# A change to a kernel

A Trainium2 kernel in raw Bass. Each change is traced through the code before it is run; then its result is given, and at the end why.

## The inputs

From the reference program:

~~~python
kernel_name = 'mk_adaln_d1_jaxref_r8_f4a0f6'
~~~

The reference program's inputs, by name, type and shape:

~~~text
L0_attn_x: float32 [2, 1024, 256]
L0_attn_Wq: float32 [256, 2048]
L0_attn_bq: float32 [2048]
L0_attn_Wk: float32 [256, 2048]
L0_attn_bk: float32 [2048]
L0_attn_Wv: float32 [256, 2048]
L0_attn_bv: float32 [2048]
L0_attn_Wo: float32 [2048, 256]
L0_attn_bo: float32 [256]
L0_ffn_wq_gate: int32 [704, 256]
L0_ffn_s_gate: float32 [704]
L0_ffn_wq_up: int32 [704, 256]
L0_ffn_s_up: float32 [704]
L0_ffn_wq_down: int32 [256, 704]
L0_ffn_s_down: float32 [256]
L0_c: float32 [2, 256]
L0_wmod: float32 [256, 1536]
~~~

## The kernel

This version passes the check below. Parts that the changes do not touch are left out, as marked.

~~~python
from contextlib import ExitStack
import numpy as np
import concourse.bass as bass
from concourse import mybir
F32 = mybir.dt.float32
F32R = mybir.dt.float32r
BF16 = mybir.dt.bfloat16
I32 = mybir.dt.int32
ALU = mybir.AluOpType
ACT = mybir.ActivationFunctionType
AX = mybir.AxisListType.X
P = 128
BATCH, SEQ, DIM = 2, 1024, 256
HEADS, DH = 16, 128
INNER = HEADS * DH
HID = 704
TOK = BATCH * SEQ
KT = DIM // P
NQ = SEQ // P
NTT = TOK // P
CH = 512
NCH = TOK // CH
HM = (HID + P - 1) // P
HLAST = HID - (HM - 1) * P
# ... lines 25 to 29 left out
SCALE = DH ** -0.5
# ... lines 31 to 33 left out
COL_BQ, COL_BK, COL_BV = 0, HEADS, 2 * HEADS
COL_C = 3 * HEADS
COL_SG = COL_C + BATCH * KT
COL_SU = COL_SG + HM
COL_SD = COL_SU + HM
NCOLS = COL_SD + KT
SROWS = NCOLS - COL_SG
MOD_SA, MOD_CA, MOD_SB, MOD_CB, MOD_GA, MOD_GB = (KT * j for j in range(6))
LATE_PAIRS = [(which, p) for p in range(HM // 2) for which in range(2)]
DOWN_PAIRS = HM // 2
GU = 8
# ... lines 45 to 52 stand in the diff
P_AT = [0, 1, 9, 11, 0, 3, 9, 13]
P_BLOCKS = 18
T_GROUPS = [(t + 4) // 4 for t in ORDER]
T_FIRST = [sum(T_GROUPS[:s]) for s in range(NQ)]
T_UNIT = sum(T_GROUPS)
ALL_UNITS = PAIRS * UNITS
WQ, WK, WV, WO = range(4)
TENSOR_PLAN = """make:K0+ make:Q0+ scores:0 turn:6.0- turn:7.0- scores:1 scores:2 turn:7.1- make:P0- turn:0.0
        make:P1- scores:3 turn:1.0 make:W00- make:K1+ scores:4 turn:1.1 make:W01- turn:2.0 make:Q1+
        make:W10- scores:5 turn:3.0 make:W11- turn:3.1 make:V0 turn:4.0 scores:6 make:V1 turn:5.0 scores:7
        turn:5.1"""
SCALAR_PLAN = """out:K0+ exp:7- turn:6.0- exp:0 split:V out:Q0+ turn:7.0- turn:7.1- high:P0- turn:0.0 exp:1 exp:2
        high:P1- high:K0+ high:Q0+ turn:1.0 out:K1+ turn:1.1 split:K exp:3 turn:2.0 exp:4 out:Q1+ turn:3.0
        split:Q exp:5 turn:3.1 turn:4.0 high:V0 high:K1+ high:V1 turn:5.0 exp:6 split:O turn:5.1 high:Q1+"""
VECTOR_PLAN = """max:0 turn:6.0- turn:7.0- turn:7.1- max:1 low:P0- add:K0+ max:2 turn:0.0 add:Q0+ low:P1- max:3
        sum:W00- turn:1.0 max:4 sum:W01- turn:1.1 turn:2.0 sum:W10- max:5 turn:3.0 sum:W11- add:K1+ turn:3.1
        turn:4.0 max:6 low:V0 add:Q1+ low:V1 max:7 turn:5.0 turn:5.1"""
POOL_PLAN = """rotate:K0+ split:V rotate:Q0+ low:K0+ low:Q0+ rotate:K1+ split:K rotate:Q1+ split:Q low:K1+ low:Q1+
        split:O"""
PLANS_0 = {
    TENSOR_PLAN: """make:P0- make:P1- mods:1 scores:0 xn:4 make:K0+ xn:5 scores:1 make:Q0+ xn:6 xn:7 scores:2 scores:3
        make:B0 turn:0.0 turn:1.0 make:B1 scores:4 turn:1.1 make:K1+ turn:2.0 scores:5 make:Q1+ turn:3.0 turn:3.1 make:V0
        turn:4.0 scores:6 make:V1 turn:5.0 scores:7 turn:5.1""",
    SCALAR_PLAN: """exp:0 out:K0+ xout:4 xout:5 exp:1 out:Q0+ xout:6 xout:7 exp:2 turn:0.0 exp:3 turn:1.0 high:K0+ high:Q0+
        turn:1.1 exp:4 out:K1+ turn:2.0 turn:3.0 exp:5 turn:3.1 out:Q1+ turn:4.0 high:V0 high:K1+ high:V1 turn:5.0 exp:6 split:O turn:5.1 high:Q1+""",
    VECTOR_PLAN: """max:0 max:1 xlow:4 xlow:5 max:2 max:3 add:K0+ xlow:6 xlow:7 turn:0.0 sum:B0 turn:1.0 add:Q0+ sum:B1
        turn:1.1 max:4 gates:0 turn:2.0 max:5 turn:3.0 add:K1+ turn:3.1
        turn:4.0 max:6 low:V0 low:V1 add:Q1+ max:7 turn:5.0 turn:5.1""",
    POOL_PLAN: """rotate:K0+ rotate:Q0+ low:K0+ low:Q0+ rotate:K1+ rotate:Q1+ low:K1+ low:Q1+ bias:0 split:O"""}
PLANS_30 = {
    TENSOR_PLAN: """make:K0+ make:Q0+ scores:0 turn:6.0- turn:7.0- scores:1 scores:2 turn:7.1- make:P0- turn:0.0
        make:P1- scores:3 turn:1.0 make:W00- make:K1+ scores:4 turn:1.1 make:W01- turn:2.0 make:Q1+
        make:W10- scores:5 turn:3.0 make:W11- make:L0 turn:3.1 make:L1 turn:4.0 scores:6 make:L2 make:L3 turn:5.0 scores:7
        make:L4 turn:5.1 make:L5""",
    SCALAR_PLAN: """out:K0+ exp:7- turn:6.0- exp:0 out:Q0+ turn:7.0- turn:7.1- float:3 high:P0- turn:0.0 exp:1 exp:2
        high:P1- high:K0+ high:Q0+ turn:1.0 out:K1+ turn:1.1 exp:3 turn:2.0 exp:4 out:Q1+ turn:3.0
        exp:5 turn:3.1 out:L0 turn:4.0 out:L1 high:K1+ out:L2 turn:5.0 out:L3 exp:6 turn:5.1 out:L4 high:Q1+ out:L5""",
    VECTOR_PLAN: """largest:0 max:0 turn:6.0- turn:7.0- turn:7.1- max:1 low:P0- add:K0+ max:2 turn:0.0 add:Q0+ largest:1
        low:P1- max:3 sum:W00- turn:1.0 max:4 sum:W01- turn:1.1 turn:2.0 sum:W10- max:5 turn:3.0 sum:W11- add:K1+ turn:3.1
        turn:4.0 max:6 largest:2 add:Q1+ max:7 turn:5.0 turn:5.1"""}
# ... lines 93 to 112 stand in the diff
        exp:5 turn:3.1 turn:4.0 high:V0 high:K1+ high:V1 turn:5.0 exp:6 turn:5.1 high:Q1+"""}
def unit_plan(plan, u):
    out = []
    last = {0: PLANS_0, ALL_UNITS - 3: UNIT_29, ALL_UNITS - 2: PLANS_30, ALL_UNITS - 1: PLANS_31, ALL_UNITS: ENDING}
# ... lines 117 to 123 stand in the diff
            if v % UNITS == (0 if which == WO else 2) and n < PAIRS and v < ALL_UNITS:
                out.append((what, which, n))
        elif name[0] in "LDXB":
            kind = {"L": "late", "D": "down", "X": "width", "B": "bias"}[name[0]]
            out.append((what, v, (kind, int(name[1:] or 0))))
        elif what in ("float", "largest", "moments", "newton", "normal", "ffn", "silu", "gu", "xn", "xout", "xlow",
                      "gates", "bias", "gated", "xn2", "h2out", "silu_table", "mods"):
            out.append((what, v, (int(name),)))
        elif name[0] in "KQ":
            if 1 <= v < ALL_UNITS:
                out.append((what, v, ("qk", v, int(name[0] == "K"), int(name[1]))))
            elif v == ALL_UNITS and what in ("make", "out") and name[1] == "0":
# ... lines 136 to 152 left out
BEFORE_LOOP = FIRST_QK + FIRST_V + [piece for what, _, piece in unit_plan(TENSOR_PLAN, 0) if what == "make"]
PIECES = FIRST_QK + FIRST_V + [piece for u in range(ALL_UNITS + 1) for what, _, piece in unit_plan(TENSOR_PLAN, u)
                               if what == "make"]
PIECE_AT = {piece: n for n, piece in enumerate(PIECES)}
RANK = {piece: sum(other[0] == piece[0] for other in PIECES[:n]) for piece, n in PIECE_AT.items()}
PER_PASS = {"qk": 4 * UNITS, "v": 2 * UNITS, "pv": 2 * UNITS, "wo": 4 * UNITS, "gate": 0, "bias": 0, "late": 0, "down": 0, "width": 0}
PIECES_PER_PASS = sum(PER_PASS.values())
class Span:
    def __init__(self, first, last, i=None):
        self.i = i
        self.units = range(first, last) if i is None else range(first + UNITS, last + UNITS)
    def work(self, plan):
        return [x for u in self.units for x in unit_plan(plan, u)]
    def count(self, n, per_round):
        return n if self.i is None else self.i * per_round + (n - per_round)
    def pieces(self, piece):
        return self.count(PIECE_AT[piece] + 1, PIECES_PER_PASS)
    def rank(self, piece, more=0):
        return self.count(RANK[piece] + more, PER_PASS[piece[0]])
# ... lines 172 to 176 left out
    def tiles(self, u, step):
        return self.count(u * NQ + step, TILES)
    def passes(self, n):
        return self.count(n, 1)
    def groups(self, u, step, more=0):
        return self.count(u * T_UNIT + T_FIRST[step] + more, UNITS * T_UNIT)
def unit_batch(u):
    return u // 2 % BATCH
def build(nc, x, wq, bq, wk, bk, wv, bv, wo, bo, wq_gate, s_gate, wq_up, s_up, wq_down, s_down, c, wmod,
          cos, sin, out):
    with ExitStack() as ctx:
        def sem(name):
            return ctx.enter_context(nc.semaphore(name))
        base = (nc.sbuf_base + 31) // 32 * 32
        KB = 1024
        A_HTH, A_HTL, A_Y = 0, 16 * KB, 32 * KB
        A_QK, A_V, A_PT = 48 * KB, 80 * KB, 112 * KB
        A_W, A_ROPE, A_RAW, A_P, A_SMALL = 148 * KB, 172 * KB, 188 * KB, 194 * KB, 194 * KB + 512 * P_BLOCKS
# ... lines 195 to 231 left out
        mod = small("mod", [P, 6 * KT, BATCH], F32)
# ... lines 233 to 239 left out
        newton = small("newton", [P, NTT], F32)
# ... lines 241 to 247 left out
        h32 = at("h32", A_PT + 28 * KB, [P, 4, CH], F32)
# ... lines 249 to 266 left out
        def late_parts(which, first, size):
# ... lines 268 to 270 left out
            parts = [(wg_full[1][:, :, first:first + main], wg_hi[:, :, HM * P + first:HM * P + first + main], 0, main)]
            if main < size:
                parts.append((wg_full[0][:, :, HID:HM * P], wg_hi[:, :, HID:HM * P], main, size))
            return parts
# ... lines 275 to 281 left out
        gu_hi = at("gu_hi", A_PT, [P, GU, CH], F32R)
        gu_lo = at("gu_lo", A_PT + 2 * KB * GU, [P, GU, CH], F32R)
        gated = at("gated", A_ROPE + 11 * KB, [P, DIM], F32)
# ... lines 285 to 294 left out
        ps_t = ctx.enter_context(nc.psum_tensor("ps_t", [P, 2, CH], F32))
        ps_r = ctx.enter_context(nc.psum_tensor("ps_r", [P, 2, CH], F32))
# ... lines 297 to 303 left out
        x_ready = [sem(f"x_ready{n}") for n in range(NCH)]
# ... lines 305 to 308 left out
        wo_all_ready = sem("wo_all_ready")
        cols_turned = sem("cols_turned")
        cols_ready = sem("cols_ready")
        tanh_ready = sem("tanh_ready")
        silu_ready = sem("silu_ready")
        mod_made = sem("mod_made")
        mod_ready = sem("mod_ready")
        var_ready = sem("var_ready")
        root_ready = sem("root_ready")
        xn_ready = sem("xn_ready")
# ... lines 319 to 324 stand in the diff
        dve_chain = sem("dve_chain")
        gain_ready = sem("gain_ready")
        w_hi_ready = [sem(f"{x}_hi_ready") for x in ("wq", "wk", "wv", "wo")]
        w_ready = [sem(f"{x}_ready") for x in ("wq", "wk", "wv", "wo")]
        scores_ready = sem("scores_ready")
        max_ready = sem("max_ready")
        exp_ready = sem("exp_ready")
        turned = sem("turned")
        pT_hi_ready = sem("pT_hi_ready")
        pT_ready = sem("pT_ready")
# ... lines 335 to 354 left out
        x2_in_ready = [sem(f"x2_in_ready{n}") for n in range(NCH)]
# ... lines 356 to 370 left out
        gu_hi_ready = sem("gu_hi_ready")
        gu_split = sem("gu_split")
        down_made = sem("down_made")
# ... lines 374 to 387 left out
        GROUPS4 = TOK // CH * KT
# ... lines 389 to 398 left out
        def gu_at(n, size):
            return gu[n % GU_F32 // 2][0:size, n % 2, :]
# ... lines 401 to 412 left out
        def _(sp):
            def load_w(j, n):
                if j == WO:
                    src = wo_t[:, bass.ds(n * 2, 2), :]
                else:
                    src = w_t[j][:, :, bass.ds(n * 2 * DH, 2 * DH)]
                sp.dma_start(w_buffers[j][0], src).then_inc(raw_ready[j], 16)
# ... lines 420 to 428 left out
            for n, src in enumerate((bq, bk, bv)):
                sp.dma_start(b_rows[n * HEADS:n * HEADS + HEADS, :], src.rearrange("(h d) -> h d", d=DH))\
# ... lines 431 to 443 left out
            for src, r0 in ((s_gate, 0), (s_up, HM)):
                sp.dma_start(s_rows[r0:r0 + HM - 1, :], src[0:(HM - 1) * P].rearrange("(m p) -> m p", p=P))\
                    .then_inc(s_rows_ready, 16)
                sp.dma_start(s_rows[r0 + HM - 1:r0 + HM, 0:HLAST],
                             src[(HM - 1) * P:HID].rearrange("(a p) -> a p", a=1)).then_inc(s_rows_ready, 16)
            sp.dma_start(s_rows[2 * HM:SROWS, :], s_down.rearrange("(k p) -> k p", p=P)).then_inc(s_rows_ready, 16)
            def swap_halves(ps, piece):
                q = RANK[piece] % 2
                src, dst = rope_buffers(piece)
                sp.wait_ge(straight_ready, ps.rank(piece, 1))
                half = DH // 2
                for a, b in ((0, half), (half, 0)):
                    sp.dma_start(dst[a:a + half, q, :], src[b:b + half, q, :])\
                        .then_inc(first_swapped[RANK[piece]] if piece in FIRST_QK else swapped_ready[q], 16)
            def run(ps):
                for u in ps.units:
                    n = u // UNITS + 1
                    qk = [piece for what, _, piece in unit_plan(TENSOR_PLAN, u) if what == "make" and piece[0] == "qk"]
# ... lines 462 to 481 left out
            for n, src in enumerate((wq_gate, wq_up)):
                sp.dma_start(int_main[n][:, :, :], src[0:4 * P, :].rearrange("(m p) d -> p m d", p=P))\
                    .then_inc(ints_ready[n], 16)
                sp.dma_start(int_rest[:, n, 0, :], src[4 * P:5 * P, :]).then_inc(ints_ready[2], 16)
                sp.dma_start(int_rest[0:HLAST, n, 1, :], src[5 * P:HID, :]).then_inc(ints_ready[2], 16)
# ... lines 487 to 506 left out
        def _(pool):
# ... lines 508 to 516 left out
            def w_low(j, n):
                raw, hi, lo = w_buffers[j]
                pool.wait_ge(w_hi_ready[j], n + 1)
                pool.tensor_tensor(lo, raw, hi.bitcast(F32), ALU.subtract).then_inc(w_ready[j], 1)
            def rotate(ps, piece):
                q, chunk = RANK[piece] % 2, piece[3]
                pool.wait_ge(swapped_ready[q], ps.count((RANK[piece] - 4) // 2 * 32 + 32, PER_PASS["qk"] // 2 * 32))
                cs = slice(chunk * CH, chunk * CH + CH)
                pool.tensor_tensor(swapped[:, q, :], swapped[:, q, :], sin_sb[:, cs], ALU.mult)
                pool.tensor_tensor(straight[:, q, :], straight[:, q, :], cos_sb[:, cs], ALU.mult).then_inc(rotated, 1)
            def qk_low(ps, piece):
# ... lines 528 to 532 left out
                pool.tensor_tensor(lo, rope_buffers(piece)[0][:, RANK[piece] % 2, :], hi.bitcast(F32), ALU.subtract)\
# ... lines 534 to 538 left out
            for n, piece in enumerate(FIRST_QK):
                buf = rope_buffers(piece)[1][:, n % 2, :]
                pool.wait_ge(first_swapped[n], 32)
                pool.tensor_tensor(buf, buf, sin_sb[:, piece[3] * CH:piece[3] * CH + CH], ALU.mult).then_inc(rotated, 1)
            def run(ps):
                for what, x, piece in ps.work(POOL_PLAN):
                    if what == "rotate":
                        rotate(ps, piece)
                    elif what == "low":
                        qk_low(ps, piece)
                    elif what == "bias":
# ... lines 550 to 557 left out
            def gate_rows(n):
                part = (slice(None), slice(4 * n, 4 * n + 4), slice(None))
                pool.tensor_tensor(y[part], y[part], g_row[0][:, n // 2, None, :].broadcast_to([P, 4, DIM]), ALU.mult)\
                    .then_inc(pool_chain, 1)
            def add_rows(n, chain):
# ... lines 563 to 565 left out
                pool.tensor_tensor(x2[part], x2[part], y[part], ALU.add).then_inc(x2_ready, 1)
            def gate_wo():
                hi, lo = wo_hi[:, 1, :], wo_lo[:, 1, :]
                pool.wait_ge(piece_made, PIECE_AT[("wo", ALL_UNITS - 3, 1, 1)] + 1)
                pool.tensor_tensor(gated[:, :], hi.bitcast(F32), lo.bitcast(F32), ALU.add).then_inc(pool_chain, 1)
                pool.wait_ge(pool_chain, 5)
                pool.tensor_tensor(gated[:, :], gated[:, :], g_row[0][:, 1, :], ALU.mult).then_inc(gated_ready, 1)
            def gate_wo_low():
                pool.wait_ge(gated_hi_ready, 1)
                pool.tensor_tensor(wo_lo[:, 1, :], gated[:, :], wo_hi[:, 1, :].bitcast(F32), ALU.subtract).then_inc(wo_gated, 1)
# ... lines 576 to 587 left out
                ins.then_inc(late_ready, 1)
            def down_high(n):
                pool.wait_ge(down_full, n + 1)
                pool.tensor_copy(wd_hi[:, 2 * n:2 * n + 2, :], wd_full[:, 2 * n:2 * n + 2, :]).then_inc(down_ready, 1)
            def h2_low(n):
                pool.wait_ge(h2_hi_ready, n + 1)
                part = (slice(None), n % KT, slice(n // KT * CH, n // KT * CH + CH))
                pool.tensor_tensor(hT_lo[part], h2_at(n), hT_hi[part].bitcast(F32), ALU.subtract).then_inc(h2_ready, 1)
            for n in range(len(LATE_PAIRS)):
                late_high(n)
# ... lines 598 to 606 stand in the diff
            add_rows(3, 7)
            h2_low(0)
            h2_low(1)
            for n in range(NCH * HM):
                size = P if n % HM < FULL else HLAST
                for j in LOW_AT.get(n, ()):
                    h2_low(j)
                if n in PAUSE_AT:
# ... lines 615 to 620 stand in the diff
                pool.tensor_tensor(low, gu_at(n, size), gu_hi[0:size, n % GU, :].bitcast(F32), ALU.subtract)\
                    .then_inc(gu_split, 1)
                if size == HLAST:
                    pool.wait_ge(gu_split, n + 1)
        @block.scalar
        def _(act):
            def w_high(j):
                raw, hi, _ = w_buffers[j]
                nc.scalar.activation(hi, raw, ACT.Copy).then_inc(w_hi_ready[j], 1)
            def qk_out(ps, piece):
# ... lines 631 to 636 left out
                head = ps.count(unit // UNITS * 2 + unit % 2, 2)
                bias = (bq_s if which == 0 else cols[:, COL_BK:COL_BK + HEADS])[:, bass.ds(head, 1)]
                nc.scalar.activation(rope_buffers(piece)[0][:, q, :], ps_r[:, ps.bank(piece), :], ACT.Identity, bias=bias,
                                     scale=SCALE if which == 0 else 1.0).then_inc(straight_ready, 1)
# ... lines 641 to 659 left out
            def col_out(first, size, n, src):
                act.wait_ge(cols_turned, n)
                nc.scalar.activation(cols[:, first:first + size], src[:, 0:size], ACT.Copy).then_inc(cols_ready, 1)
            def mod_out(n, src):
                first, last = ((MOD_SA, MOD_SB), (MOD_SB, MOD_GB + KT))[n]
                nc.scalar.activation(mod[:, first:last, :], src[:, 0:(last - first) * BATCH].rearrange("p (j b) -> p j b", b=BATCH),
# ... lines 666 to 670 left out
            def whiten(t):
                act.wait_ge(shift_ready, 1)
                ins = nc.scalar.activation(xn[:, t, :], x_in[:, t, :], ACT.Identity, bias=shift_x2[:, t:t + 1], scale=rstd[:, t:t + 1])
                if t % 4 == 3:
                    ins.then_inc(xn_ready, 1)
            def roots(n, tiles):
                act.wait_ge(var_ready, n)
                nc.scalar.activation(root[:, tiles], var[:, tiles], ACT.Sqrt).then_inc(root_ready, 1)
            def h_out(n):
                k, b = n % KT, n // KT // 2
                act.wait_ge(xn_turned, n + 1)
# ... lines 682 to 688 stand in the diff
            act.wait_ge(cols_ready, 1)
            nc.scalar.activation(tanh_c[:, :], cols[:, COL_C:COL_SG], ACT.Tanh, scale=0.5).then_inc(tanh_ready, 1)
            roots(1, slice(0, NTT // 2))
            act.wait_ge(mod_made, 1)
            mod_out(0, ps_s[:, 1, :])
            col_out(0, COL_C, 2, ps_s[:, 0, COLS_BANK[1]:SEQ])
            for j in (WK, WQ):
                act.wait_ge(raw_ready[j], 16)
                w_high(j)
            act.wait_ge(gain_ready, 1)
            for n in range(GROUPS4 // 2):
# ... lines 700 to 725 left out
            def turn_out(ps, u, step, j):
                k0, k1 = groups_of(ORDER[step])[j]
                act.wait_ge(turned, ps.groups(u, step, j + 1))
                nc.scalar.activation(
                    turned_at(ORDER[step], k0, k1)(pT_hi),
                    ps_t[:, (T_FIRST[step] + j) % 2, 0:(k1 - k0) * P].rearrange("p (k q) -> p k q", q=P),
                    ACT.Copy).then_inc(pT_hi_ready, 1)
            def exponentials(ps, u, step):
# ... lines 734 to 737 left out
                nc.scalar.activation(probs[:, P_AT[step] * P:(P_AT[step] + t + 1) * P], ps_s[:, step % 2, 0:(t + 1) * P],
                                     ACT.Exp, bias=neg_max[:, t:t + 1], scale=-1.0,
                                     accum_out=row_sum[:, u % 2, t:t + 1]).then_inc(exp_ready, 1)
            def to_float(which):
                act.wait_ge(ints_ready[which], (16, 16, 64, 32)[which])
                if which < 2:
                    ins = nc.scalar.activation(f_main[which][:, :, :], int_main[which][:, :, :], ACT.Copy, bias=-ZERO_POINT)
                elif which == 2:
                    nc.scalar.activation(f_rest[:, :, 0, :], int_rest[:, :, 0, :], ACT.Copy, bias=-ZERO_POINT)
                    ins = nc.scalar.activation(f_rest[0:HLAST, :, 1, :], int_rest[0:HLAST, :, 1, :], ACT.Copy, bias=-ZERO_POINT)
                else:
                    ins = nc.scalar.activation(f_down[:, :, :], int_down[:, :, :], ACT.Copy, bias=-ZERO_POINT)
                ins.then_inc(wf_ready[which], 1)
            def late_out(ps, piece):
                which, first, size = late_span(piece[1])
                act.wait_ge(piece_made, ps.pieces(piece))
                src = ps_r[:, ps.bank(piece), 0:KT * size].rearrange("p (k h) -> p k h", k=KT)
                for full, _, h0, h1 in late_parts(which, first, size):
                    ins = nc.scalar.activation(full, src[:, :, h0:h1], ACT.Copy)
# ... lines 757 to 762 left out
            def normal(t):
                act.wait_ge(rstd2_ready, t // 8 + 1)
                nc.scalar.activation(xn2[t // 4][:, t % 4, :], x2[:, t, :], ACT.Identity, bias=shift_x2[:, t:t + 1],
                                     scale=rstd[:, t:t + 1]).then_inc(xn2_ready, 1)
            def h2_parts(n, src):
                k, b = n % KT, n // KT // 2
                shift, gain = mod[:, MOD_SB + k, b:b + 1], mod[:, MOD_CB + k, b:b + 1]
                nc.scalar.activation(h2_at(n), src, ACT.Identity, bias=shift, scale=gain)
                nc.scalar.activation(hT_hi[:, k, n // KT * CH:n // KT * CH + CH], src, ACT.Identity, bias=shift,
                                     scale=gain).then_inc(h2_hi_ready, 1)
            def h2_out(n):
# ... lines 774 to 776 left out
                h2_parts(n, ps_t[:, n % 2, :])
            def gate_silu(n):
                m = n % HM
                size = P if m < HM - 1 else HLAST
# ... lines 781 to 783 left out
                nc.scalar.activation(silu_g[0:size, n % 2, :], ps_s[0:size, n % 2, 0:CH], ACT.Silu,
                                     scale=cols[0:size, COL_SG + m:COL_SG + m + 1])\
                    .then_inc(silu_g_ready, 1)
            def gu_high(n):
                m = n % HM
                size = P if m < HM - 1 else HLAST
                act.wait_ge(gu_ready, n + 1)
                if n >= GU:
                    act.wait_ge(down_made, (n - GU) // HM * 2 + 2)
                nc.scalar.activation(gu_hi[0:size, n % GU, :], gu_at(n, size), ACT.Copy).then_inc(gu_hi_ready, 1)
            def split_weights(ps, j, n):
                act.wait_ge(raw_ready[j], ps.count(n * 16 + 16, 16))
# ... lines 796 to 800 left out
            def do(ps, what, x, piece):
                if what == "exp":
# ... lines 803 to 821 left out
                elif what == "gated":
                    act.wait_ge(gated_ready, 1)
                    nc.scalar.activation(wo_hi[:, 1, :], gated[:, :], ACT.Copy).then_inc(gated_hi_ready, 1)
# ... lines 825 to 835 left out
            for n in range(HM, NCH * HM):
# ... lines 837 to 844 left out
                for j in TURN_AT.get(n, ()):
                    h2_out(j)
            gu_high(NCH * HM - 1)
        @block.vector
        def _(dve):
# ... lines 850 to 855 left out
            def norm(src, dst, tiles, tile_ready, done):
                moments(src, tiles, tile_ready)
                reciprocal_roots(tiles)
                normalise(src, dst, tiles, done)
            def moments(src, tiles, tile_ready):
                for t in tiles:
                    if t % 4 == 0:
                        tile_ready(t // 4)
                    last = nc.vector.bn_stats(bn[:, t, :], src[:, t, :])
                spreads(last, tiles)
            def spreads(last, tiles):
                link(last)
                for t in tiles:
                    last = nc.vector.bn_aggr(mv[:, t, :], bn[:, t, :])
                link(last)
                part = slice(tiles[0], tiles[-1] + 1)
                nc.vector.tensor_scalar(var[:, part], mv[:, part, 1], EPS, None, ALU.add).then_inc(var_ready, 1)
            def reciprocal_roots(tiles):
# ... lines 874 to 877 left out
                link(nc.vector.tensor_tensor(newton[:, part], rstd[:, part], rstd[:, part], ALU.mult))
                link(nc.vector.tensor_tensor(newton[:, part], newton[:, part], var[:, part], ALU.mult))
                link(nc.vector.tensor_scalar(newton[:, part], newton[:, part], -0.5, 1.5, ALU.mult, ALU.add))
                link(nc.vector.tensor_tensor(rstd[:, part], rstd[:, part], newton[:, part], ALU.mult))
            def normalise(src, dst, tiles, done):
                for t in tiles:
                    ins = nc.vector.tensor_scalar(dst(t), src[:, t, :], mv[:, t, 0:1], rstd[:, t:t + 1],
                                                  ALU.subtract, ALU.mult)
                    if t % 4 == 3:
                        ins.then_inc(done, 1)
            dve.wait_ge(tanh_ready, 1)
            link(nc.vector.scalar_tensor_tensor(silu_c[:, :], tanh_c[:, :], 1.0, cols[:, COL_C:COL_SG], ALU.add, ALU.mult))
            nc.vector.tensor_scalar(silu_c[:, :], silu_c[:, :], 0.5, None, ALU.mult).then_inc(silu_ready, 1)
            norm(x_in, lambda t: xn[:, t, :], range(NTT // 2), lambda n: dve.wait_ge(x_ready[n], 16), xn_ready)
            def gains(n):
                part = (slice(None), slice((MOD_CA, MOD_CB)[n], (MOD_CA, MOD_CB)[n] + KT), slice(None))
                dve.wait_ge(mod_ready, n + 1)
                nc.vector.tensor_scalar(mod[part], mod[part], 1.0, None, ALU.add).then_inc(gain_ready, 1)
# ... lines 896 to 902 stand in the diff
                    .then_inc(hT_ready, 1)
            late = slice(NTT // 2, NTT)
            for n in range(GROUPS4 // 2):
                if n in (0, 2):
                    dve.wait_ge(x_ready[2 + n // 2], 16)
                    for t in range(NTT // 2 + 2 * n, NTT // 2 + 2 * n + 4):
                        last = nc.vector.bn_stats(bn[:, t, :], x_in[:, t, :])
                h_low(n)
            spreads(last, range(NTT // 2, NTT))
            reciprocal_roots(range(NTT // 2, NTT))
            nc.vector.scalar_tensor_tensor(shift_x2[:, late], mv[:, late, 0], -1.0, rstd[:, late], ALU.mult, ALU.mult)\
                .then_inc(shift_ready, 1)
            def qk_add(ps, piece):
# ... lines 916 to 918 left out
                nc.vector.tensor_tensor(here[:, q, :], here[:, q, :], there[:, q, :], ALU.add).then_inc(qk_sum, 1)
            def v_low(ps, piece):
# ... lines 921 to 923 left out
                nc.vector.tensor_tensor(v_lo[part], ps_r[:, ps.bank(piece), :].rearrange("p (t n) -> p t n", t=2),
                                        v_hi[part].bitcast(F32), ALU.subtract).then_inc(v_ready, 1)
            def o_low(ps, piece):
                chunk = piece[2]
                dve.wait_ge(o_hi_ready, ps.rank(piece, 1))
                nc.vector.tensor_tensor(o_lo[:, chunk, :], ps_r[:, ps.bank(piece), :], o_hi[:, chunk, :].bitcast(F32),
                                        ALU.subtract).then_inc(o_ready, 1)
            def cosine(n):
                buf = rope_buffers(FIRST_QK[n])[0][:, n % 2, :]
                dve.wait_ge(first_swapped[n], 32)
                link(nc.vector.tensor_tensor(buf, buf, cos_sb[:, FIRST_QK[n][3] * CH:FIRST_QK[n][3] * CH + CH], ALU.mult))
            def first_low(n):
# ... lines 936 to 938 left out
                nc.vector.tensor_tensor(lo, rope_buffers(FIRST_QK[n])[0][:, n % 2, :], hi.bitcast(F32), ALU.subtract)\
# ... lines 940 to 959 left out
            def bias_row(ps, piece):
# ... lines 961 to 966 left out
                nc.vector.tensor_tensor(y[:, 0, :], ps_r[:, ps.bank(piece), 0:DIM], more, ALU.add)\
                    .then_inc(attn_bias_ready, 1)
            def gate_columns():
                gains(1)
                dve.wait_ge(cols_ready, 3)
                gates, scaled = mod[:, MOD_GA:MOD_GB + KT, :], mod[:, MOD_GB:MOD_GB + KT, :]
                nc.vector.tensor_scalar(sign[:, :, :], gates, 0.0, 2.0, ALU.is_ge, ALU.mult)
                link(nc.vector.scalar_tensor_tensor(magnitude[:, :, :], gates, -1.0, gates, ALU.mult, ALU.max))
                link(nc.vector.tensor_scalar(magnitude[:, :, :], magnitude[:, :, :], 0.25, None, ALU.max))
                link(nc.vector.scalar_tensor_tensor(gates, sign[:, :, :], -1.0, magnitude[:, :, :], ALU.add, ALU.mult))
                nc.vector.tensor_tensor(scaled, scaled, cols[:, COL_SD:COL_SD + KT, None].broadcast_to([P, KT, BATCH]),
                                        ALU.mult).then_inc(gates_ready, 1)
            def turn_low(ps, u, step, j):
                t = ORDER[step]
                k0, k1 = groups_of(t)[j]
                if u * T_UNIT + T_FIRST[step] + j == T_FIRST[1]:
                    dve.wait_ge(hT_ready, GROUPS4)
                dve.wait_ge(pT_hi_ready, ps.groups(u, step, j + 1))
                nc.vector.tensor_tensor(
                    turned_at(t, k0, k1)(pT_lo),
                    ps_t[:, (T_FIRST[step] + j) % 2, 0:(k1 - k0) * P].rearrange("p (k q) -> p k q", q=P),
                    turned_at(t, k0, k1)(pT_hi).bitcast(F32), ALU.subtract).then_inc(pT_ready, 1)
            def wo_add(ps, piece):
# ... lines 990 to 992 left out
                if j == 0:
                    nc.vector.reciprocal(inv_sum[:, u % 2, 4 * chunk:4 * chunk + 4],
                                         row_sum[:, u % 2, 4 * chunk:4 * chunk + 4]).then_inc(inv_ready, 1)
                    dve.wait_ge(inv_ready, ps.count(RANK[piece] // 2 + 1, PER_PASS["wo"] // 2))
# ... lines 997 to 1001 left out
                for s in range(2):
                    t = 4 * chunk + 2 * j + s
                    tt = unit_batch(u) * NQ + t
                    ins = nc.vector.scalar_tensor_tensor(
                        total[:, tt, :], ps_r[:, ps.bank(piece), s * DIM:s * DIM + DIM], inv_sum[:, u % 2, t:t + 1],
                        total[:, tt, :], ALU.mult, ALU.add)
                ins.then_inc(y_added, 1)
            def x2_moments(n):
# ... lines 1010 to 1014 left out
                for t in tiles:
                    last = nc.vector.bn_stats(bn[:, t, :], x2[:, t, :])
                link(last)
                for t in tiles:
                    last = nc.vector.bn_aggr(mv[:, t, :], bn[:, t, :])
                link(last)
                part = slice(tiles[0], tiles[-1] + 1)
                link(nc.vector.tensor_scalar(var[:, part], mv[:, part, 1], EPS, None, ALU.add))
            def x2_roots(n):
# ... lines 1024 to 1026 left out
                link(nc.vector.tensor_scalar(guess[:, part], guess[:, part], -1.0, float(0x5f3759df), ALU.mult, ALU.add))
                for step in range(3):
                    link(nc.vector.scalar_tensor_tensor(newton[:, part], root_of, -0.5, root_of, ALU.mult, ALU.mult))
                    link(nc.vector.tensor_tensor(newton[:, part], newton[:, part], var[:, part], ALU.mult))
                    link(nc.vector.scalar_tensor_tensor(rstd[:, part] if step == 2 else root_of, newton[:, part], 1.5, root_of,
                                                        ALU.add, ALU.mult))
                nc.vector.scalar_tensor_tensor(shift_x2[:, part], mv[:, part, 0], -1.0, rstd[:, part], ALU.mult, ALU.mult)\
                    .then_inc(rstd2_ready, 1)
            def row_max(ps, u, step):
# ... lines 1036 to 1040 left out
                nc.vector.tensor_tensor_reduce(rows, rows, mask_wide[:, SEQ - n_keys:SEQ], -1.0, -MASKED, ALU.add, ALU.min,
                                               accum_out=neg_max[:, t:t + 1]).then_inc(max_ready, 1)
            def weights_max(which):
# ... lines 1044 to 1048 left out
                elif which == 2:
                    nc.vector.tensor_reduce(largest_rest[:, :], f_rest[:, :, 0, :], AX, ALU.max, apply_absolute_value=True)
                    nc.vector.tensor_reduce(largest_last[0:HLAST, :], f_rest[0:HLAST, :, 1, :], AX, ALU.max,
# ... lines 1052 to 1060 left out
            def gate_times_up(n):
                m = n % HM
                size = P if m < HM - 1 else HLAST
                dve.wait_ge(silu_g_ready, n + 1)
                up = ps_s[HLAST:P, n % 2, 0:CH]
# ... lines 1066 to 1068 left out
                if n >= GU_F32:
                    dve.wait_ge(gu_split, n - GU_F32 + 1)
                nc.vector.scalar_tensor_tensor(gu_at(n, size), up,
                                               cols[0:size, COL_SU + m:COL_SU + m + 1], silu_g[0:size, n % 2, :], ALU.mult, ALU.mult)\
                    .then_inc(gu_ready, 1)
            def do(ps, what, x, piece):
# ... lines 1075 to 1080 left out
                elif what == "moments":
                    x2_moments(*piece)
                elif what == "newton":
                    x2_roots(*piece)
                elif what == "width":
# ... lines 1086 to 1092 left out
                else:
                    {"qk": qk_add, "v": v_low, "pv": o_low, "wo": wo_add, "bias": bias_row}[piece[0]](ps, piece)
            def run(ps):
                for work in ps.work(VECTOR_PLAN):
# ... lines 1097 to 1101 left out
            def finish(first, size, src):
                part = (slice(None), slice(first, first + size), slice(None))
                link(nc.vector.tensor_tensor(src, src, g_row[1][:, first // NQ, None, :].broadcast_to([P, size, DIM]), ALU.mult))
                ins = nc.vector.tensor_tensor(y[part], src, x2[part], ALU.add)
                ins.then_inc(out_ready, size)
            for n in range(HM, NCH * HM):
                m = n % HM
                gate_times_up(n)
                if m in (2, 3):
                    j = n // HM * 2 - 2 + m - 2
# ... lines 1112 to 1117 stand in the diff
        @block.tensor
        def _(pe):
            def three(out, stationary, moving, first, last):
                (shi, slo), (mhi, mlo) = stationary, moving
                nc.tensor.matmul(out, shi, mhi, start=first, stop=False)
                nc.tensor.matmul(out, shi, mlo, start=False, stop=False)
                return nc.tensor.matmul(out, slo, mhi, start=False, stop=last)
            def two(out, stationary, moving, first, last):
                (shi, slo), (mhi, mlo) = stationary, moving
                nc.tensor.matmul(out, shi, mhi, start=first, stop=False)
                if mlo is None:
                    return nc.tensor.matmul(out, slo, mhi, start=False, stop=last)
                return nc.tensor.matmul(out, shi, mlo, start=False, stop=last)
            def wait_bank(ps, piece):
# ... lines 1132 to 1146 left out
                elif old[0] == "width":
                    pe.wait_ge(wide_ready, 1)
                elif old[0] == "bias":
# ... lines 1150 to 1156 left out
            def make(ps, piece):
# ... lines 1158 to 1166 left out
                elif piece[0] == "v":
                    _, pb, j = piece
                    if pb == 1:
                        pe.wait_ge(hT_ready, GROUPS4 // 2 + KT * (j // 2 + 1))
# ... lines 1171 to 1206 left out
                elif piece[0] == "bias":
# ... lines 1208 to 1212 left out
                elif piece[0] == "width":
                    pe.wait_ge(largest_ready, 1)
                    ins = nc.tensor.transpose(dst[0:1, 0:P], largest_of[:, :], ident[:, :])
                elif piece[0] == "gate":
                    pe.wait_ge(gates_ready, 1)
                    for b in range(BATCH):
                        for k in range(KT):
                            column = mod[:, (MOD_GA, MOD_GB)[piece[1]] + k, b:b + 1]
# ... lines 1221 to 1236 left out
            def scores(ps, u, step):
# ... lines 1238 to 1244 left out
                if step < 2:
                    pe.wait_ge(qk_ready, ps.count(4 * u + (2 if t < 4 else 4), PER_PASS["qk"]))
# ... lines 1247 to 1249 left out
                    ins = three(ps_s[:, step % 2, k0:k0 + size], q, qk_at(u % 2, 1, k0, size), True, True)
                ins.then_inc(scores_ready, 1)
            def turn(ps, u, step, j):
                t = ORDER[step]
                k0, k1 = groups_of(t)[j]
                if j == 0:
                    pe.wait_ge(exp_ready, ps.tiles(u, step + 1))
                bank = (T_FIRST[step] + j) % 2
                if u * T_UNIT + T_FIRST[step] + j >= 2:
# ... lines 1259 to 1264 stand in the diff
                                              probs[:, (P_AT[step] + k) * P:(P_AT[step] + k) * P + P], ident[:, :])
                ins.then_inc(turned, 1)
            pe.wait_ge(consts_ready, 1)
            def turn_rows(src, size, dst):
                nc.tensor.transpose(dst, src[:, :], ident[0:size, 0:size]).then_inc(cols_turned, 1)
            def modulation(n, dst):
                for j in ((0, 1), (2, 3, 4, 5))[n]:
                    for k in range(KT):
                        for kk in range(KT):
                            at_ = (KT * (j - 2 * n) + k) * BATCH
                            src = wmod_a[:, kk, j, k * P:k * P + P] if j < 4 else wmod_g[:, kk, j - 4, k * P:k * P + P]
                            ins = nc.tensor.matmul(dst[:, at_:at_ + BATCH], src,
# ... lines 1277 to 1282 left out
            modulation(0, ps_s[:, 1, :]).then_inc(mod_made, 1)
            pe.wait_ge(b_rows_ready, 48)
            turn_rows(b_rows, 3 * HEADS, ps_s[:, 0, COLS_BANK[1]:COLS_BANK[1] + 3 * HEADS])
            def turn_tokens(tile, bank, ready, n, done):
                k, chunk = n % KT, n // KT
                pe.wait_ge(ready, chunk + 1)
                for t in range(4):
                    ins = nc.tensor.transpose(ps_t[:, bank, t * P:t * P + P], tile(4 * chunk + t)[:, k * P:k * P + P],
                                              ident[:, :])
                ins.then_inc(done, 1)
# ... lines 1293 to 1298 stand in the diff
                    nc.tensor.matmul(ps_r[:, 1, :], mask_wide[:, 0:P], mask_wide[:, 0:CH], start=True, stop=True)
            pe.wait_ge(pool_chain, 2)
            for n in range(GROUPS4 // 2):
                turn_xn(n)
                warm((1, 2, 2, 1)[n])
            pe.wait_ge(w_ready[WK], 1)
            for n, piece in enumerate(FIRST_QK):
                pe.wait_ge(hT_ready, KT * (n // 2) + KT)
                make(Span(0, 0), piece)
            pe.wait_ge(w_ready[WV], 1)
            for piece in FIRST_V:
                make(Span(0, 0), piece)
# ... lines 1311 to 1316 left out
            def turn_xn2(n):
# ... lines 1318 to 1323 left out
                for t in range(4):
                    ins = nc.tensor.transpose(ps_t[:, n % 2, t * P:t * P + P], xn2[chunk][:, t, k * P:k * P + P], ident[:, :])
                ins.then_inc(xn2_turned, 1)
            def do(ps, what, x, piece):
                if what == "scores":
                    scores(ps, x, *piece)
# ... lines 1330 to 1337 left out
                else:
                    make(ps, piece)
# ... lines 1340 to 1343 left out
            pe.wait_ge(hT_ready, GROUPS4)
# ... lines 1345 to 1347 left out
            def down(n, j, wide_weights):
                pe.wait_ge(gu_split, n * HM + HM)
                if n == 0:
                    pe.wait_ge(y_added, 1 + 4 * ALL_UNITS)
                    pe.wait_ge(h2_hi_ready, GROUPS4 // 2)
# ... lines 1353 to 1357 left out
                ins.then_inc(down_made, 1)
            def down_part(out, t, chunk, m, wide_weights):
                slot, at_ = (chunk * HM + m) % GU, t * P
                hi, lo = gu_hi[:, slot, at_:at_ + P], gu_lo[:, slot, at_:at_ + P]
# ... lines 1362 to 1398 left out
            def chunks(wide_weights):
# ... lines 1400 to 1404 left out
                        do(ending, what, x, piece)
                for n in range(HM, NCH * HM):
                    chunk, m = divmod(n, HM)
                    gate_up(n, wide_weights)
                    for j in TURN_AT.get(n, ()):
                        turn_xn2(j)
                    if m in (2, 3):
                        if n == HM + 2:
                            pe.wait_ge(down_ready, DOWN_PAIRS)
                        down(chunk - 1, m - 2, wide_weights)
# ... lines 1415 to 1426 stand in the diff
                chunks(False)
            with pe.Else():
                chunks(True)
def rotary_tables():
    inv_freq = np.float32(1.0) / (10000.0 ** (np.arange(0, DH, 2) / DH)).astype(np.float32)
    freqs = np.arange(SEQ, dtype=np.float32)[None, :] * inv_freq[:, None]
    cos = np.cos(freqs.astype(np.float64)).astype(np.float32)
    sin = np.sin(freqs.astype(np.float64)).astype(np.float32)
    return np.concatenate([cos, cos]), np.concatenate([-sin, sin])
INPUTS = ["L0_attn_x", "L0_attn_Wq", "L0_attn_bq", "L0_attn_Wk", "L0_attn_bk", "L0_attn_Wv", "L0_attn_bv",
# ... lines 1437 to 1452 left out
~~~

## The check

Each version is built for the chip and then run in the instruction-level simulator with its race detector on. The run must end, and the outputs must be finite and agree with the reference within bounds. A version can fail by a data race, a semaphore race, a deadlock, NaN or inf, wrong values, a read of memory that it has not written, or a refusal by the build. The simulator fills memory that was never written with NaN and refuses most reads of bytes that still belong to an earlier tile.

## Change 1, to the kernel above

~~~diff
--- before.py
+++ after.py
@@ -45,8 +45,8 @@
 GU_F32 = 4
 NORMAL_AT = {6: 2}
 EARLY_NORMAL_AT = {9: 3}
-TURN_AT = {7: (4,), 8: (5,), 13: (6,), 14: (7,)}
-LOW_AT = {0: (2,), 1: (3,), 8: (4, 5), 14: (6,), 15: (7,)}
+TURN_AT = {8: (4,), 9: (5,), 13: (6,), 14: (7,)}
+LOW_AT = {0: (2,), 1: (3,), 9: (4,), 10: (5,), 14: (6,), 15: (7,)}
 PAUSE_AT = {1: 1}
 OUT_TILES = [(2 * n, 2) for n in range(NTT // 2 - 2)] + [(n, 1) for n in range(NTT - 4, NTT)]
 ORDER = [0, 7, 1, 6, 2, 5, 3, 4]
@@ -93,20 +93,20 @@
 PLANS_31 = {
     TENSOR_PLAN: """make:K0+ make:Q0+ scores:0 turn:6.0- turn:7.0- scores:1 scores:2 turn:7.1- make:P0- turn:0.0
         make:P1- scores:3 turn:1.0 make:W00- make:X scores:4 turn:1.1 turn:2.0 make:W01- scores:5 make:D0 turn:3.0
-        make:W10- turn:3.1 turn:4.0 make:W11- scores:6 make:D1 turn:5.0 scores:7 make:D2 turn:5.1""",
+        make:D1 turn:3.1 scores:6 make:D2 turn:4.0 make:W10- scores:7 turn:5.0 make:W11- turn:5.1""",
     SCALAR_PLAN: """out:K0+ exp:7- turn:6.0- exp:0 out:Q0+ turn:7.0- turn:7.1- high:P0- turn:0.0 exp:1 exp:2
-        high:P1- turn:1.0 turn:1.1 exp:3 turn:2.0 exp:4 gated:0 out:D0 turn:3.0
-        exp:5 turn:3.1 turn:4.0 out:D1 exp:6 turn:5.0 out:D2 turn:5.1""",
+        high:P1- turn:1.0 turn:1.1 exp:3 turn:2.0 exp:4 gated:0 turn:3.0 out:D0
+        exp:5 turn:3.1 out:D1 turn:4.0 out:D2 exp:6 turn:5.0 turn:5.1""",
     VECTOR_PLAN: """largest:3 max:0 turn:6.0- turn:7.0- turn:7.1- max:1 low:P0- max:2 turn:0.0 moments:0
-        low:P1- max:3 sum:W00- turn:1.0 width:X max:4 turn:1.1 turn:2.0 sum:W01- max:5 turn:3.0 sum:W10- turn:3.1 turn:4.0
-        sum:W11- max:6 max:7 turn:5.0 turn:5.1"""}
+        low:P1- max:3 turn:1.0 sum:W00- width:X max:4 turn:1.1 turn:2.0 max:5 sum:W01- turn:3.0 turn:3.1
+        max:6 turn:4.0 max:7 turn:5.0 sum:W10- turn:5.1"""}
 ENDING = {
     TENSOR_PLAN: """turn:6.0- turn:7.0- turn:7.1- make:P0- make:P1- xn2:0 xn2:1 make:W00- make:W01- make:W10- make:W11-
         xn2:2 xn2:3 ffn:0 ffn:1 ffn:2 ffn:3 ffn:4 ffn:5""",
     SCALAR_PLAN: """exp:7- turn:6.0- turn:7.0- turn:7.1- silu_table:0 high:P0- normal:0 normal:1 normal:2 normal:3
         normal:4 normal:5 normal:6 normal:7 high:P1- h2out:0 h2out:1 h2out:2 silu:0 h2out:3 silu:1 gu:0 silu:2 gu:1 silu:3 gu:2
         silu:4 gu:3 silu:5 gu:4""",
-    VECTOR_PLAN: """turn:6.0- turn:7.0- turn:7.1- moments:1 newton:0 low:P0- low:P1- sum:W00- sum:W01-
+    VECTOR_PLAN: """turn:6.0- turn:7.0- turn:7.1- sum:W11-- moments:1 newton:0 low:P0- low:P1- sum:W00- sum:W01-
         sum:W10- sum:W11- moments:2 ffn:0 ffn:1 moments:3 ffn:2 newton:2 ffn:3 ffn:4 ffn:5"""}
 UNIT_29 = {SCALAR_PLAN: """out:K0+ exp:7- turn:6.0- exp:0 out:Q0+ turn:7.0- turn:7.1- high:P0- turn:0.0 exp:1 float:0 exp:2
         high:P1- high:K0+ high:Q0+ turn:1.0 float:1 out:K1+ turn:1.1 exp:3 turn:2.0 exp:4 out:Q1+ float:2 turn:3.0
@@ -117,7 +117,7 @@
     plan = last.get(u, {}).get(plan, plan)
     for token in plan.split():
         what, name = token.rstrip("+-").split(":")
-        v = u + {"+": 1, "-": -1}.get(token[-1], 0)
+        v = u + token.count("+") - token.count("-")
         if what == "split":
             which = "QKVO".index(name)
             n = v // UNITS + (which != WO)
@@ -319,6 +319,7 @@
         xn_turned = sem("xn_turned")
         hhi_ready = sem("hhi_ready")
         hT_ready = sem("hT_ready")
+        plain_ready = sem("plain_ready")
         shift_ready = sem("shift_ready")
         attn_bias_ready = sem("attn_bias_ready")
         pool_chain = sem("pool_chain")
@@ -598,9 +599,9 @@
             gate_wo_low()
             down_high(0)
             down_high(1)
+            down_high(2)
             pool.wait_ge(y_added, 1 + 4 * (ALL_UNITS - 1))
             gate_rows(2)
-            down_high(2)
             pool.wait_ge(rstd2_ready, 1)
             gate_rows(3)
             add_rows(2, 6)
@@ -615,6 +616,8 @@
                     pool.wait_ge(rstd2_ready, PAUSE_AT[n] + 1)
                 pool.wait_ge(gu_hi_ready, n + 1)
                 low = gu_lo[:, n % GU, :]
+                if n == NCH * HM - 1:
+                    break
                 if size == HLAST:
                     low = gu_hi[HLAST:P, n % GU, :]
                     pool.wait_ge(gu_split, n)
@@ -682,7 +685,8 @@
                 if n >= 4:
                     act.wait_ge(hT_ready, n - 3)
                 src, shift, gain = ps_t[:, n % 2, :], mod[:, k, b:b + 1], mod[:, KT + k, b:b + 1]
-                nc.scalar.activation(h32[:, n % 4, :], src, ACT.Identity, bias=shift, scale=gain)
+                if n < GROUPS4 // 2:
+                    nc.scalar.activation(h32[:, n % 4, :], src, ACT.Identity, bias=shift, scale=gain)
                 nc.scalar.activation(hT_hi[:, k, n // KT * CH:n // KT * CH + CH], src, ACT.Identity, bias=shift,
                                      scale=gain).then_inc(hhi_ready, 1)
             col_out(COL_C, BATCH * KT, 1, ps_s[:, 0, COLS_BANK[0]:SEQ])
@@ -896,7 +900,16 @@
             gains(0)
             dve.wait_ge(cols_ready, 2)
             nc.vector.tensor_scalar(bq_s[:, :], cols[:, COL_BQ:COL_BQ + HEADS], SCALE, None, ALU.mult).then_inc(bq_ready, 1)
+            def h_plain(n):
+                k, b = n % KT, n // KT // 2
+                dve.wait_ge(hhi_ready, n + 1)
+                dve.wait_ge(hT_ready, n - 3)
+                nc.vector.tensor_scalar(h32[:, n % 4, :], ps_t[:, n % 2, :], mod[:, KT + k, b:b + 1], mod[:, k, b:b + 1],
+                                        ALU.mult, ALU.add).then_inc(plain_ready, 1)
             def h_low(n):
+                if n >= GROUPS4 // 2:
+                    h_plain(n)
+                    dve.wait_ge(plain_ready, n - GROUPS4 // 2 + 1)
                 dve.wait_ge(hhi_ready, n + 1)
                 part = (slice(None), n % KT, slice(n // KT * CH, n // KT * CH + CH))
                 nc.vector.tensor_tensor(hT_lo[part], h32[:, n % 4, :], hT_hi[part].bitcast(F32), ALU.subtract)\
@@ -1112,6 +1125,11 @@
                     dve.wait_ge(g_ready, 2)
                     dve.wait_ge(down_made, j + 1)
                     finish(2 * j, 2, ps_r[:, j % 2, :].rearrange("p (t n) -> p t n", t=2))
+            last = NCH * HM - 1
+            dve.wait_ge(gu_hi_ready, last + 1)
+            dve.wait_ge(gu_split, last)
+            nc.vector.tensor_tensor(gu_hi[HLAST:P, last % GU, :], gu_at(last, HLAST),
+                                    gu_hi[0:HLAST, last % GU, :].bitcast(F32), ALU.subtract).then_inc(gu_split, 1)
             for j in range(4):
                 dve.wait_ge(down_made, (NCH - 1) * 2 + j + 1)
                 finish(NTT - 4 + j, 1, (ps_r, ps_t)[j // 2][:, j % 2, None, 0:DIM])
@@ -1259,6 +1277,7 @@
                     pe.wait_ge(pT_ready, ps.groups(u, step, j - 1))
                 elif j == 0:
                     pe.wait_ge(hhi_ready, GROUPS4)
+                    pe.wait_ge(plain_ready, GROUPS4 // 2)
                 for k in range(k0, k1):
                     at_ = (k if t < 4 else k0 + k1 - 1 - k) - k0
                     ins = nc.tensor.transpose(ps_t[:, bank, at_ * P:at_ * P + P],
@@ -1293,6 +1312,8 @@
             def turn_xn(n):
                 if n >= 2:
                     pe.wait_ge(hhi_ready, n - 1)
+                if n >= GROUPS4 // 2 + 2:
+                    pe.wait_ge(plain_ready, n - GROUPS4 // 2 - 1)
                 turn_tokens(lambda t: xn[:, t, :], n % 2, xn_ready, n, xn_turned)
             def warm(times):
                 for _ in range(times):
@@ -1415,12 +1436,13 @@
                 pe.wait_ge(out_ready, NTT - 4)
                 pe.wait_ge(h2_hi_ready, GROUPS4)
                 outs = [ps[:, j, 0:DIM] for ps in (ps_r, ps_t) for j in range(2)]
-                for m in range(HM):
-                    pe.wait_ge(gu_split, (NCH - 1) * HM + m + 1)
-                    for t in range(4):
+                for t, parts in ((0, range(0, 4)), (1, range(0, 4)), (2, range(0, 4)), (0, range(4, HM)),
+                                 (1, range(4, HM)), (2, range(4, HM)), (3, range(0, HM))):
+                    for m in parts:
+                        pe.wait_ge(gu_split, (NCH - 1) * HM + m + 1)
                         ins = down_part(outs[t], t, NCH - 1, m, wide_weights)
-                        if m == HM - 1:
-                            ins.then_inc(down_made, 1)
+                    if HM - 1 in parts:
+                        ins.then_inc(down_made, 1)
             pe.wait_ge(wide_ready, 1)
             some_wide = pe.value_load(wide[0:1, 0:1], min_val=0, max_val=1)
             with pe.If(some_wide == 0):
~~~

### Trace

1. Hunks in order.
 - `TURN_AT`, `LOW_AT`: transposes and outputs 4, 5 move to n=8, 9; `h2_low` 4, 5 to n=9, 10.
 - Plans for unit 31 and the ending: order of W/D pieces in `ps_r`, their ACT and DVE consumers; `sum:W11--` in the ending; `v` counts signs.
 - New semaphore `plain_ready`.
 - Pool: `down_high(2)` before the `y_added` wait; the last gu subtraction is skipped by `break`.
 - ACT: `h32` written only for n<4. DVE: `h_plain` writes `h32` for n=4..7 from `ps_t`.
 - DVE: the last gu subtraction, `gu_hi[64:128, 7]`, increments `gu_split`.
 - PE: two waits on `plain_ready`; the final down loop is regrouped by token tile over `ps_r`/`ps_t`.

2. Constants: HM=6, HLAST=64, NCH=4, GROUPS4=8, so 24 gate/up steps. T_GROUPS=[1,2,1,2,1,2,1,2], T_FIRST=[0,1,3,4,6,7,9,10], T_UNIT=12. The sign count gives `sum:W11--` at u=ALL_UNITS the value ALL_UNITS-2, the unit whose W11 is made under PLANS_31 as `W11-`. `rstrip("+-")` removes both signs, so the name is `W11`.

3. Does `h_plain` read written data? It runs for n=4..7 with b=1. `mod[:, KT + k, b]` is written by `gains(0)` on DVE with `gain_ready`; ACT waits `gain_ready` before its `h_out` loop and then raises `hhi_ready`, which `h_plain` awaits, so the same-engine read is ordered through ACT. `mod[:, k, b]` comes from `mod_out(0)`, awaited through `mod_ready` in `gains(0)`. Both pointer scalars are F32, input PSUM, output SBUF: legal for VectorE.

4. Is slot `h32[:, n%4]` free and visible? n=4 reuses slot 0, last read by `h_low(0)`; `dve.wait_ge(hT_ready, 1)` closes that. `h_low(4)` reads after `plain_ready >= 1`, n=7 after 4. The Trainium skill's VectorE page says the drain alone does not secure a same-engine read after write; the semaphore is there. The pT region overlapping `h32` (offset hidden in part) is guarded on DVE by `hT_ready, GROUPS4` at group 1. Rounding differs from ACT's fused form by an ulp or so, harmless since hi+lo reproduces the DVE value.

5. PSUM conflict on `ps_t`? ACT reads bank n%2, raises `hhi_ready` n+1, then DVE reads it. PE overwrites bank 0 at `turn_xn(6)`, after `plain_ready >= 6-4-1 = 1`; `turn_xn(7)` after 2. The first attention transposes, groups 0 and 1 (both with j==0), wait for `plain_ready` 4; group 2 onwards waits `pT_ready`. Engines are kept apart per bank.

6. Deadlock in unit 0? PE: scores:0 xn:4 K0 xn:5 scores:1 Q0 xn:6. xn:6 needs xlow:4, behind max:0 and max:1 on DVE; scores:1 is already issued. xlow:4 needs xout:4, behind exp:0 and out:K0, both fed. xn:7 needs xlow:5, fed by xout:5. turn:0.0 needs xlow:7, behind max:2, max:3, add:K0+; scores:2, 3 precede turn:0.0 on PE, and scores:3 needs exp:1, which precedes xout:6 on ACT. add:K0+ depends on the Pool's rotation of K0, not on the turn. No cycle.

7. Unit 31, `ps_r`. From P0 on, piece order is P0 P1 W00 X W01 D0 D1 D2 W10 W11, then P0 P1 of the ending. With two alternating banks (`ps.bank` itself is hidden), D0 needs X consumed, D1 needs sum W01, D2 needs out:D0, W10 needs out:D1, W11 needs out:D2, ending P0 needs sum W10, P1 needs sum W11.
 - sum W01 on DVE follows max:5; scores:5 precedes D0 on PE. Closed.
 - out:D0 follows turn:3.0 on ACT; PE turn:3.0 precedes D1. exp:5 needs max:5, met before D1. ACT turn:3.1 needs PE turn:3.1, which needs `pT_ready` up to group 3 (turn:2.0, before max:5). Closed.
 - scores:6 needs exp:4, before out:D0. PE turn:4.0 follows D2; ACT turn:4.0 follows out:D1. W10 needs out:D1, earlier on ACT. scores:7 needs exp:5. W11 needs out:D2, after turn:4.0. PE turn:5.1 needs DVE turn:4.0, after max:6. DVE turn:5.0 follows max:7; scores:7 precedes turn:5.0. No cycle.

8. Ending. PE turn:7.0- needs exp:7-, first on ACT, with max:7 done. PE P1 waits on sum W11, on DVE after turn:7.1-; PE turn:7.1- precedes P0. Closed. Overwriting of o chunk 1 by the ending's P1 comes after W11 on PE's in-order matmuls. `inv_sum[:, u % 2]` for unit 30 is not reused by unit 31's parity.

9. Gating: Pool `gate_rows(2)` waits `y_added >= 1 + 4*(ALL_UNITS-1)`, which counts W11 of unit 30, so it fires after the deferred sum. Then `rstd2_ready` 1 comes from newton:0, later on DVE without needing `gate_rows(2)` as far as printed. `down_high(2)` waits `down_full` 3, raised by out:D2 in unit 31, which needs nothing from later Pool work; `gated:0` is earlier on ACT. `pool_chain` counts do not change.

10. Last gu step, n=23: slot 7, `gu_at` slot 3. DVE waits `gu_hi_ready` 24 and `gu_split` 23. Old readers of slot 7 (n=15, chunk 2) are covered by ACT's `down_made >= (23-8)//6*2+2 = 6` ahead of `gu_hi_ready` 24. Both inputs start at partition 0, so there is no quadrant mismatch; the output starts at 64. Pool gives 23 increments, DVE the 24th after seeing 23, so no wait can be met by a different increment. DVE issues this before it waits for the final `down_made`, and PE waits 24 only at m=5. Closed.

11. `TURN_AT` shift: ACT's `gu_high(8)` waits `down_made` 2; PE gives it at n=9 after `turn_xn2(5)`, which should need only chunk 2's normalised rows (`NORMAL_AT` 6) and bank 1 freed by output 3. Pool's `h2_low(4)` at n=9 follows ACT's output at n=8. Chunk 2's gate_up at n=12 needs low 5, done by Pool at n=10. The waits of `turn_xn2` and the aliasing of `xn2` are left out.

12. Final down: t=0,1,2 on m=0..3, then m=4,5 each, then t=3 whole. Four outputs lie in four banks, so the groups do not clear one another's bits. `down_made` rises in order t=0..3 from 6 to 10, matching `(NCH-1)*2+j+1`. DVE `finish(0)` works in bank 0 while PE is in other banks.

13. Nothing printed fails. The riskiest new access is DVE's second read of `ps_t` for n=4..7, closed against ACT's read by `dve.wait_ge(hhi_ready, n + 1)` and against PE's overwrite by `pe.wait_ge(plain_ready, n - GROUPS4 // 2 - 1)` and the `plain_ready` wait in `turn`. The residual risk is in hidden aliasing and hidden waits around the moved pieces. Forecast: it passes.

Verdict before the run: it passes the check (chance of passing: 82 in 100).

### Result

The version passed the check. It also gave the right result on a Trainium2 chip.

## Why change 1 passed

A near version failed with a data race:

~~~text
PsumBankConflict: PSUM bank conflict (core 0): DVE READ(ps_t) and the earlier Activation READ(ps_t) both use PSUM bank 4, partitions 0-31, and nothing orders them: the earlier instruction is Activation instruction #42 and engine DVE is only synchronized with Activation instructions through #37.
Prior Instruction I-815 : ACT Activation wait:S[hT_ready]>=1 out=[dt.float32r@hT_hi_49_set+1024:[[4096, 128], [1, 512]]] in=[dt.float32@ps_t_set:[[1024, 128], [1, 512]], dt.float32@mod_77_set+1:[[24, 128], [1, 1]], dt.float32@mod_77_set+5:[[24, 128], [1, 1]], 0] func=ActivationFunctionType.Identity  update:S[hhi_ready]++1
[cut]
~~~

From that version to this one:

~~~diff
--- before.py
+++ after.py
@@ -903,5 +903,5 @@
             def h_plain(n):
                 k, b = n % KT, n // KT // 2
-                dve.wait_ge(xn_turned, n + 1)
+                dve.wait_ge(hhi_ready, n + 1)
                 dve.wait_ge(hT_ready, n - 3)
                 nc.vector.tensor_scalar(h32[:, n % 4, :], ps_t[:, n % 2, :], mod[:, KT + k, b:b + 1], mod[:, k, b:b + 1],
@@ -1278,4 +1278,5 @@
                 elif j == 0:
                     pe.wait_ge(hhi_ready, GROUPS4)
+                    pe.wait_ge(plain_ready, GROUPS4 // 2)
                 for k in range(k0, k1):
                     at_ = (k if t < 4 else k0 + k1 - 1 - k) - k0
~~~

It holds where `h_plain` makes DVE a second reader of `ps_t[:, n % 2, :]`, the bank from which ACT makes `hT_hi` for n=4 to 7. The deciding rule, from the PSUM skill page and reported in the message, is that two engines may not use one bank and quadrant at once, even when both only read. The line that keeps it is `dve.wait_ge(hhi_ready, n + 1)`: ACT's activation on that bank raises `hhi_ready`, so DVE starts after it.

The near version had `dve.wait_ge(xn_turned, n + 1)` there. That shows only that PE has filled the bank, which is also what ACT awaits in `h_out`, so ACT and DVE could read together. The message names this pair: I-815, with `wait:S[hT_ready]>=1` (n=4) and output `hT_hi` at +1024, against a DVE read of bank 4, with DVE synchronized only through ACT #37 while ACT's read is #42.

PE's later overwrite is held separately: `turn_xn(6)` waits for `plain_ready` 1, `turn_xn(7)` for 2, and the first two attention groups for 4. Only the wait for 4 is new against the near version; the message does not concern it.

The trace in hindsight. Step 5 decided it: it states that ACT reads the bank, raises `hhi_ready` n+1, and only then DVE reads, and that PE waits on `plain_ready` (6-4-1 = 1, then 2, then 4). The near version lacked ACT before DVE, which the message reports, and the wait for 4; the diff leaves the waits in `turn_xn` unchanged.

The pass settles for the simulator the doubts in steps 7, 9 and 11 that rested on left-out lines: `ps.bank`, the increment of `down_full`, what `newton:0` awaits before it raises `rstd2_ready`, and the waits of `turn_xn2` with the `xn2` aliasing. The chip's right result is separate evidence for the run made there.

To carry over. When a change gives a second engine a read of a PSUM bank, check that it waits on the first reader's completion and not only on the producer's, and that the next writer's waits cover both readers.
